# A change to a kernel

A Trainium2 kernel in Tile. Each change is traced through the code before it is run; then its result is given, and at the end why.

## The inputs

From the reference program:

~~~python
kernel_name = 'mk_metaformer_d2_conv_nhwc96_6f033f'
~~~

The reference program's inputs, by name, type and shape:

~~~text
x: float32 [1, 64, 64, 96]
L0_conv_in_proj_w: float32 [96, 384]
L0_conv_conv_w: float32 [192, 1, 3, 3]
L0_conv_conv_b: float32 [192]
L0_conv_x_proj_w: float32 [192, 38]
L0_conv_dt_proj_w: float32 [6, 192]
L0_conv_dt_proj_b: float32 [192]
L0_conv_A_log: float32 [192, 16]
L0_conv_D_skip: float32 [192]
L0_conv_out_proj_w: float32 [192, 96]
L0_conv_ln_g: float32 [192]
L0_conv_ln_b: float32 [192]
L0_ffn_W1: float32 [384, 96]
L0_ffn_b1: float32 [384]
L0_ffn_W2: float32 [96, 384]
L0_ffn_b2: float32 [96]
L1_conv_W_in: float32 [384, 96]
L1_conv_conv_w: float32 [192, 192, 3, 3]
L1_conv_conv_b: float32 [192]
L1_conv_x_proj_w: float32 [38, 192]
L1_conv_dt_proj_w: float32 [192, 6]
L1_conv_dt_proj_b: float32 [192]
L1_conv_A_logs: float32 [192, 16]
L1_conv_Ds: float32 [192]
L1_conv_W_out: float32 [96, 192]
L1_ffn_W1: float32 [384, 96]
L1_ffn_b1: float32 [384]
L1_ffn_W2: float32 [96, 384]
L1_ffn_b2: float32 [96]
~~~

## The kernel

This version passes the check below. Parts that the changes do not touch are left out, as marked.

~~~python
import math
from contextlib import ExitStack
import concourse.bass as bass
import concourse.tile as tile
from concourse import mybir
from concourse.masks import make_identity
from concourse._compat import with_exitstack
F32 = mybir.dt.float32
F16 = mybir.dt.float16
BF16 = mybir.dt.bfloat16
FP8 = mybir.dt.float8e5
I32 = mybir.dt.int32
# ... lines 13 to 15 left out
PSUM = bass.MemoryType.PSUM
DRAM = bass.MemoryType.DRAM
P = 128
HW = 64
L = HW * HW
# ... lines 21 to 23 left out
NST = 16
RANK = 6
HID = 384
CH = 512
NCH = L // CH
ROWS = CH // HW
GP = (128, 64)
GK = (16, 8)
NG, GC, NQ, NK = 6, 32, 4, 4
NS = 4
SC = L // NS
XB, XC, XW = 32, 64, 80
# ... lines 36 to 39 left out
TS = sum((n1 - n0) * t for n0, n1, t in BUCKETS)
LOG1P = (2.00000001, 0.66666322, 0.40024595, 0.27965158, 0.28157778)
def grid(ap):
    return ap.rearrange("p (a b) -> p a b", b=HW)
def cols(ap):
    return ap.rearrange("p (h w) -> p w h", w=HW)
def view(ap, order):
    return grid(ap) if order == 0 else cols(ap)
LANES = (slice(0, 64), slice(64, 128))
def place(c):
    return c % 4 // 2, c // 4 * 2 + c % 2
def chunk(c):
    return slice(c * CH, (c + 1) * CH)
def split_columns(ap):
    return ap.rearrange("p (b r w) -> p w b r", b=2, w=HW)
def by_half(ap):
    return ap.rearrange("p (w b h r) -> h p w b r", b=2, h=2, r=16)
class Net:
    def __init__(self, ctx, tc, x, out):
        self.tc, self.nc, self.out = tc, tc.nc, out
        nc = self.nc
        cp = ctx.enter_context(tc.tile_pool(name="const", bufs=1))
        rp = ctx.enter_context(tc.tile_pool(name="res", bufs=1))
        self.dram = ctx.enter_context(tc.tile_pool(name="scratch", bufs=1, space=DRAM))
# ... lines 64 to 68 left out
        self.ident = cp.tile([P, P], F32, tag="ident", name="ident")
        make_identity(nc, self.ident)
        self.identb = cp.tile([P, P], BF16, tag="identb", name="identb")
        nc.vector.tensor_copy(self.identb, self.ident)
        self.fold4 = cp.tile([P, GC], F32, tag="fold4", name="fold4")
        nc.vector.tensor_reduce(self.fold4, self.ident.rearrange("p (c q) -> p c q", q=NQ), AX.X, ALU.add)
# ... lines 75 to 85 left out
    def norm_chunk(self, pool, c, eps, dtype, name):
# ... lines 87 to 90 left out
        def spread(t):
            return t.unsqueeze(2).to_broadcast([P, 4, CD])
# ... lines 93 to 95 left out
        nc.vector.scalar_tensor_tensor(xc, spread(m), -1.0 / CD, x, ALU.mult, ALU.add)
# ... lines 97 to 102 left out
        nc.vector.tensor_tensor(xn, xc, spread(r), ALU.mult, saturate=False)
        return xn
    def to_channels(self, t, xn, ident, to, order="c (p j) -> c j p", keep=lambda instruction: None):
        nc = self.nc
        t4 = t.rearrange(order, j=4)
        for j in range(4):
            keep(nc.tensor.transpose(t4[0:CD, j, :], xn[:, j, :], ident))
        nc.scalar.copy(to, t[0:CD])
    def layer0(self, w, w1):
        nc, tc = self.nc, self.tc
        with ExitStack() as ctx:
# ... lines 114 to 121 left out
            self.bc_d = [self.scratch(f"bc0{o}", [2, NST, L]) for o in range(2)]
            self.dt_d = [self.scratch(f"dt0{g}", [P, L]) for g in range(2)]
            self.du_d = [self.scratch(f"du0{g}", [P, L]) for g in range(2)]
            self.u_d = [self.scratch(f"u0{g}", [GP[g], L]) for g in range(2)]
# ... lines 126 to 130 left out
    def weights0(self, wp, w):
# ... lines 132 to 144 left out
        self.cw = [load(f"cw{g}", w["conv_w"][g * P : (g + 1) * P, :], nc.scalar) for g in range(2)]
# ... lines 146 to 148 left out
        self.na16 = [load("na0", w["a_log0"]), wp.tile([P, NST], F32, tag="na1", name="na10")]
# ... lines 150 to 154 left out
        for t in self.na16:
            nc.scalar.activation(t, t, AF.Exp)
        self.wg, self.wb = [], []
        for to, name, at in ((self.wg, "wg", 3), (self.wb, "wb", 4)):
            for g in range(2):
                t = const(f"{name}{g}", CD)
                nc.gpsimd.tensor_scalar(t, w_out[g], self.vec[g][:, at : at + 1], None, ALU.mult)
# ... lines 162 to 164 left out
        nc.gpsimd.memset(self.gain[XB : XB + 32], 1.0 / EPS)
# ... lines 166 to 171 left out
        for r in LANES:
            nc.vector.tensor_tensor(self.dup[:, r], self.ident[:, 0:64], self.ident[:, 64:128], ALU.add)
        self.mean = const("mean", P)
        nc.gpsimd.memset(self.mean, 1.0 / DI)
        self.rows = [const(f"rows{i}", 2) for i in range(3)]
        for i, t in enumerate(self.rows):
            nc.gpsimd.memset(t, 0.0)
            for k in range(2):
                if i == 2:
                    nc.gpsimd.memset(t[LANES[k], k : k + 1], 1.0 / DI)
                elif i == k:
                    nc.gpsimd.memset(t[:, k : k + 1], 1.0 / DI)
        self.diag = []
        for g in range(2):
            t = wp.tile([P, 9, 64], F32, tag=f"diag{g}", name=f"diag{g}")
            nc.vector.tensor_tensor(
                t,
                self.dup[:, 0:64].unsqueeze(1).to_broadcast([P, 9, 64]),
                self.cw[g].unsqueeze(2).to_broadcast([P, 9, 64]),
# ... lines 191 to 193 left out
    def padded(self, li, pool):
        nc = self.nc
        pad = [pool.tile([P, HW + 2, HW + 2], F32, tag=f"pad{g}", name=f"pad{li}{g}") for g in range(2)]
        for t in pad:
            nc.gpsimd.memset(t[:, 0 : HW + 2 : HW + 1, :], 0.0)
            nc.gpsimd.memset(t[:, 1 : HW + 1, 0 : HW + 2 : HW + 1], 0.0)
        return pad
    def in_proj(self, ps, tag, xt, pad, c, name, keep=lambda instruction: None):
        nc = self.nc
        for g in range(2):
            t = ps.tile([P, CH], F32, tag=tag, name=f"in{name}{g}")
            keep(nc.tensor.matmul(t, self.w_in[:, g * P : (g + 1) * P], xt, start=True, stop=True))
            dst = pad[g][:, 1 + c * ROWS : 1 + (c + 1) * ROWS, 1 : HW + 1]
            (nc.scalar.copy if g == 0 else nc.vector.tensor_copy)(dst, grid(t))
    def front0(self, w, pad):
        nc, tc = self.nc, self.tc
        with ExitStack() as ctx:
# ... lines 211 to 217 left out
            for c in range(NCH):
                xn = self.norm_chunk(lp, c, self.eps6, F32, f"a{c}")
                self.to_channels(pe.tile([P, CH], F32, tag="e", name=f"tr0{c}"), xn, self.ident, xt[:, chunk(c)])
                self.in_proj(pm, "m", xt[:, chunk(c)], pad, c, f"0{c}")
# ... lines 222 to 226 left out
    def image(self, pad, g, rows, c, tap):
        dy, dx = divmod(tap, 3)
        return pad[g][rows, c * ROWS + dy : c * ROWS + dy + ROWS, dx : dx + HW]
    def conv_ends(self, ep, pm, pad):
        nc = self.nc
        ue = ep.tile([P, 6, TE], F32, tag="ue", name="ue")
        n = -(-TE // HW)
        ab = [[pm.tile([P, n * HW], F32, tag="m", name=f"eab{o}{way}") for way in range(2)] for o in range(2)]
        cc = [pm.tile([P, n * HW], F32, tag="m", name=f"ecc{o}") for o in range(2)]
        for turn in range(2):
            for o in range(2):
                for tap in range(9):
                    dy, dx = divmod(tap, 3)
                    def product(t, to, g, r, way):
                        at = (HW - n) * way
                        if o == 0:
                            v = pad[g][r, at + dy : at + dy + n, dx : dx + HW]
                        else:
                            v = pad[g][r, dy : dy + HW, at + dx : at + dx + n].rearrange("p h w -> p w h")
# ... lines 246 to 251 left out
        for o in range(2):
            s1 = ep.tile([P, n * HW], F32, tag="es1", name=f"es1{o}")
            nc.scalar.activation(s1, cc[o], AF.Sigmoid, bias=b1)
            for way, r in enumerate(LANES):
                def first(t):
                    return (t[:, ::-1] if way else t)[:, 0:TE]
                s0 = ep.tile([P, n * HW], F32, tag="es0", name=f"es0{o}{way}")
                nc.scalar.activation(s0, ab[o][way], AF.Sigmoid, bias=b0)
                nc.vector.scalar_tensor_tensor(
                    ue[:, 2 * o + way], first(ab[o][way]), b0, first(s0), ALU.add, ALU.mult
                )
                nc.vector.scalar_tensor_tensor(
                    ue[r, 4 + o], first(cc[o][r]), b1[r], first(s1[r]), ALU.add, ALU.mult
                )
        return ue
    def conv0(self, vp, pm, pad):
# ... lines 268 to 282 left out
        for c0 in range(0, NCH, 4):
# ... lines 284 to 297 left out
            for c in pair:
                u = finish(0, ab[c], bias[0], from_psum(0), self.y[0][:, chunk(c)], f"a{c}")
                nc.sync.dma_start(self.u_d[0][:, chunk(c)], u)
            for s, t in cc.items():
                u = finish(1, t, bias[1], from_psum(1), self.y[1][:, chunk(s)], f"c{s}")
                for h, r in enumerate(LANES):
                    nc.sync.dma_start(self.u_d[1][:, chunk(c0 + s % 2 + 2 * h)], u[r])
            for c in (c0 + 1, c0 + 3):
                acc = vp.tile([P, CH], F32, tag="acc", name=f"acc{c}")
                for tap in range(9):
                    src, by = self.image(pad, 0, slice(0, P), c, tap), self.cw[0][:, tap : tap + 1]
# ... lines 309 to 312 left out
                u = finish(0, acc, 0.0, from_sbuf, self.y[0][:, chunk(c)], f"a{c}")
                nc.sync.dma_start(self.u_d[0][:, chunk(c)], u)
    def gate0(self, vp, pm, xt, pad):
# ... lines 316 to 321 left out
        for s in range(NCH // 2):
            c0 = s // 2 * 4 + s % 2
            z1 = pm.tile([P, CH], F32, tag="m", name=f"z1{s}")
            for h, c in enumerate((c0, c0 + 2)):
                x = xt[:, chunk(c)]
# ... lines 327 to 329 left out
                silu(z0, self.sz[0][:, chunk(c)], f"a{c}")
            silu(z1, self.sz[1][:, chunk(s)], f"c{s}")
    def out_proj(self, t, y, w, c, keep=lambda instruction: None):
# ... lines 333 to 335 left out
        for j in range(4):
            at = [slice(k * CH + j, (k + 1) * CH, 4) for k in (c, s)]
            keep(nc.tensor.matmul(t[:, j, :], y[0][:, at[0]], w[0], start=True, stop=False))
            keep(nc.tensor.matmul(t[:, j, :], y[1][r, at[1]], w[1][r], start=False, stop=True))
    def scan_ends(self, ep, ps, ue):
# ... lines 341 to 346 left out
        for d in range(4):
            t = ps.tile([P, CH], F32, tag="e", name=f"xe{d}")
# ... lines 349 to 353 left out
        for i, at in enumerate((XB, XC)):
            rows = self.dram.tile([4, TS], F32, tag=f"re{i}", name=f"re{i}")
            t = tile6(f"bce{i}", TS)
            o = 0
            for n0, n1, k in BUCKETS:
                m = n1 - n0
                nc.sync.dma_start(
                    rows[:, o : o + m * k].rearrange("d (n t) -> n d t", n=m), xe[at + n0 : at + n1, :, 0:k]
                )
                o += m * k
            nc.sync.dma_start(t[:, 0:4, :], rows.unsqueeze(0).to_broadcast([P, 4, TS]))
            by_way = rows.rearrange("(o w) t -> w o t", w=2)
# ... lines 366 to 369 left out
        for j in range(3):
            t = ps.tile([P, 2, TE], F32, tag="e", name=f"de{j}")
# ... lines 372 to 379 left out
            s = slice(2 * j, 2 * j + 2)
            nc.scalar.activation(z[:, s, :], t, AF.Abs, bias=bias)
            nc.scalar.activation(dt[:, s, :], t, AF.Relu, bias=bias)
        self.softplus(ep, flat(z), flat(dt), 6 * TE, "e")
# ... lines 384 to 401 left out
        for i, (n0, n1, k) in enumerate(BUCKETS):
            m = n1 - n0
            part = (slice(None), slice(None), slice(o, o + m * k))
            for g, s in ((0, slice(0, 4)), (1, slice(4, 6))):
# ... lines 406 to 418 left out
        t = ps.tile([P, CH], F32, tag="e", name="leastt")
        nc.tensor.matmul(t[0:1, 0:P], one, self.ident, start=True, stop=True)
# ... lines 421 to 432 left out
        nc.scalar.activation(v, v, AF.Exp, scale=-1.0)
# ... lines 434 to 446 left out
    def add_ends(self, pm, x):
# ... lines 448 to 454 left out
        whole = TE // HW
        for way in range(2):
# ... lines 457 to 460 left out
            add(v[:, 0:whole, :], t[:, 0 : whole * HW].rearrange("p (w h) -> p w h", w=whole))
            add(v[:, whole, 0 : TE % HW], t[:, whole * HW : TE])
        add(y1[LANES[0], 0:TE], x[LANES[0], 4])
        add(y1[LANES[1], ::-1][:, 0:TE], x[LANES[1], 4])
        for way in range(2):
            for h, r in enumerate(LANES):
# ... lines 467 to 470 left out
                add(v[:, 0:whole], by_half(t[:, 0 : whole * HW])[k])
                add(v[:, whole, 0, :], t[:, whole * HW + 16 * k : whole * HW + 16 * k + 16])
    def scan_all(self):
        nc, tc = self.nc, self.tc
        with ExitStack() as ctx:
            up = ctx.enter_context(tc.tile_pool(name="ua", bufs=1))
            ps = ctx.enter_context(tc.tile_pool(name="ps_ua", bufs=4, space=PSUM))
            u = [up.tile([P, L], F32, tag=f"u{g}", name=f"ua{g}") for g in range(2)]
# ... lines 479 to 482 left out
            for c in range(NCH):
                h, s = place(c)
                r = LANES[h]
                nc.scalar.activation(self.y[1][r, chunk(s)], u[1][r, chunk(c)], AF.Copy, scale=self.d4[1][r])
            self.projections(0, up, ps, u)
        for g in range(2):
            self.scan_group(g)
        with tc.tile_pool(name="ps_ob", bufs=2, space=PSUM) as ps:
            for c in range(NCH):
                t = ps.tile([P, 4, CD], F32, tag="ob", name=f"ob{c}")
                self.out_proj(t, self.sz, self.wb, c)
                nc.vector.tensor_tensor(self.res[:, c], self.res[:, c], t, ALU.add)
    def projections(self, li, up, ps, u):
        nc, tc = self.nc, self.tc
        gain = self.gain
        with tc.tile_pool(name=f"pj{li}", bufs=1) as pj, tc.tile_pool(name=f"sp{li}", bufs=2) as sp:
            xd = [pj.tile([XW, L], F32, tag=f"xd{o}", name=f"xd{li}{o}") for o in range(2)]
            for o in range(2):
                for c in range(NCH):
                    t = ps.tile([P, CH], F32, tag="ps", name=f"xd{li}{o}{c}")
                    for g in range(2):
                        nc.tensor.matmul(
                            t[0:XW],
                            self.w_x[g][0 : GP[g]],
                            view(u[g][0 : GP[g], :], o)[:, c * ROWS : (c + 1) * ROWS, :],
# ... lines 508 to 510 left out
                    nc.vector.tensor_scalar(
                        xd[o][:, c * CH : (c + 1) * CH], t[0:XW], gain[0:XW], None, ALU.mult
                    )
                nc.sync.dma_start(self.bc_d[o][0], xd[o][XB : XB + NST, :])
                nc.sync.dma_start(self.bc_d[o][1], xd[o][XC : XC + NST, :])
            n = L // 4
            for g in range(2):
                bias = self.vec[g][:, 1:2]
                for q in range(4):
                    z = sp.tile([P, n], F32, tag="z", name=f"z{li}{g}{q}")
                    dt = sp.tile([P, n], F32, tag="dt", name=f"dt{li}{g}{q}")
                    for h in range(n // CH):
                        at = q * n + h * CH
                        t = ps.tile([P, CH], F32, tag="ps", name=f"dt{li}{g}{q}{h}")
                        nc.tensor.matmul(
                            t,
                            self.w_dt[:, g * P : (g + 1) * P],
                            xd[0][0:RANK, at : at + CH],
                            start=True,
                            stop=True,
                        )
                        s = slice(h * CH, (h + 1) * CH)
                        nc.scalar.activation(z[:, s], t, AF.Abs, bias=bias)
                        nc.scalar.activation(dt[:, s], t, AF.Relu, bias=bias)
                    self.softplus(sp, z, dt, n, f"{li}{g}{q}")
                    at = slice(q * n, (q + 1) * n)
                    nc.sync.dma_start(self.dt_d[g][:, at], dt)
# ... lines 538 to 544 stand in the diff
        nc.scalar.activation(zz, z, AF.Square)
        p = sp.tile([P, n], F32, tag="p", name=f"p{name}")
        nc.vector.tensor_scalar(p, zz, LOG1P[4], None, ALU.mult)
# ... lines 548 to 554 stand in the diff
        with ExitStack() as ctx:
            gp = ctx.enter_context(tc.tile_pool(name=f"sg0{g}", bufs=1))
            st = ctx.enter_context(tc.tile_pool(name=f"st0{g}", bufs=2))
            ps = ctx.enter_context(tc.tile_pool(name=f"ps_y0{g}", bufs=1, space=PSUM))
            du = gp.tile([P, L], F32, tag="du", name=f"du0{g}")
            nc.sync.dma_start(du, self.du_d[g])
            na = gp.tile([P, GK[g]], F32, tag="na", name=f"na0{g}")
            nc.scalar.activation(na, self.a_log[g], AF.Exp)
            a = gp.tile([P, GK[g]], F32, tag="a", name=f"a0{g}")
            nc.vector.tensor_scalar(a, na, -1.0, None, ALU.mult)
            s0 = gp.tile([P, L], F32, tag="s0", name=f"s00{g}")
            nc.sync.dma_start(s0, self.dt_d[g])
            s1 = gp.tile([P, L], F32, tag="s1", name=f"s10{g}")
            for o in range(2):
                self.sum_dt(s0, s1, g, o)
                acc = [ps.tile([P, CH], F32, tag=f"acc{c}", name=f"acc0{g}{o}{c}") for c in range(NCH)]
                for k in range(GK[g]):
                    b, cc = self.load_bc(0, st, g, o, k)
                    nc.gpsimd.tensor_tensor(grid(b), grid(b), view(du, o), ALU.mult)
                    hs = self.states_cumsum(st, b, (s0, s1), a[:, k : k + 1], na[:, k : k + 1], f"{g}{o}{k}")
                    nc.vector.tensor_tensor(hs, hs, cc, ALU.mult)
                    for c in range(NCH):
                        nc.tensor.matmul(
                            acc[c],
                            self.ident if g == 0 else self.dup,
                            hs[:, chunk(c)],
# ... lines 581 to 583 left out
                for c in range(NCH):
                    if g == 0:
                        y = view(self.y[0], o)[:, c * ROWS : (c + 1) * ROWS, :]
                        nc.vector.tensor_tensor(y, y, grid(acc[c]), ALU.add)
                    elif o == 0:
                        h, s = place(c)
                        y = self.y[1][LANES[h], chunk(s)]
                        nc.vector.tensor_tensor(y, y, acc[c][LANES[h]], ALU.add)
                    else:
                        for h, r in enumerate(LANES):
                            y = split_columns(self.y[1][r])[:, c * ROWS : (c + 1) * ROWS]
                            nc.vector.tensor_tensor(y, y, by_half(acc[c][r])[h], ALU.add)
    def load_bc(self, li, st, g, o, k):
        nc = self.nc
        tiles = []
        for i, tag in enumerate("bc"):
            t = st.tile([P, L], F32, tag=tag, name=f"{tag}{li}{g}{o}{k}", bufs=1)
            if g == 0:
                nc.sync.dma_start(t, self.bc_d[o][i, k : k + 1, :].to_broadcast([P, L]))
            else:
                for h in range(2):
                    row = self.bc_d[o][i, k + 8 * h : k + 8 * h + 1, :]
# ... lines 606 to 608 left out
    def sum_dt(self, s0, s1, g, o):
        nc = self.nc
        ones = self.one.to_broadcast([P, L])
        if o == 0:
            nc.scalar.copy(s1, s0)
        else:
            nc.sync.dma_start(s0, self.dt_d[g])
            nc.scalar.copy(grid(s1), cols(s0))
# ... lines 617 to 620 left out
    def states_cumsum(self, st, b, sums, a, na, name):
# ... lines 622 to 634 left out
        for i, h in enumerate(hs):
            for q in range(8):
                s = slice(q * n, (q + 1) * n)
                d = st.tile([P, n], F32, tag="d", name=f"d{name}{i}{q}")
                nc.scalar.activation(d, sums[i][:, s], AF.Exp, scale=a)
# ... lines 640 to 642 left out
    def open1(self, w):
# ... lines 644 to 649 left out
        self.cw1 = [kp.tile([P, 9, DI], F32, tag=f"cw{k}", name=f"cw1{k}") for k in range(2)]
# ... lines 651 to 687 left out
    def keep(self, instruction):
        self.tc.keep_in_program_order(instruction)
    def centred(self, s, chunks):
        nc, keep = self.nc, self.keep
        y0, y1 = self.y
        m = [self.pa.tile([P, CH], F32, tag="a", name=f"m{c}") for c in chunks]
        for t, c in zip(m, chunks):
            keep(nc.tensor.matmul(t, self.mean, y0[:, chunk(c)], start=True, stop=False))
        for t, r in zip(m, LANES):
            keep(nc.tensor.matmul(t, self.mean[r], y1[r, chunk(s)], start=False, stop=True))
        self.sq[s] = []
        for t, c, r in zip(m, chunks, LANES):
            nc.vector.tensor_tensor(y0[:, chunk(c)], y0[:, chunk(c)], t, ALU.subtract)
            nc.vector.tensor_tensor(y1[r, chunk(s)], y1[r, chunk(s)], t[r], ALU.subtract)
        for g, at in ((0, chunk(chunks[0])), (0, chunk(chunks[1])), (1, chunk(s))):
            sq = self.tp.tile([P, CH], F32, tag="sq", name=f"sq{s}{len(self.sq[s])}")
            nc.scalar.activation(sq, self.y[g][:, at], AF.Square)
            self.sq[s].append(sq)
            nc.gpsimd.tensor_tensor(self.y[g][:, at], self.y[g][:, at], self.sz[g][:, at], ALU.mult)
    def variance(self, s, chunks):
        nc = self.nc
        v = self.po.tile([2, CH], F32, tag="o", name=f"ov{s}")
        for i, sq in enumerate(self.sq.pop(s)):
            self.keep(nc.tensor.matmul(v, self.rows[i], sq, start=i == 0, stop=i == 2))
# ... lines 712 to 728 left out
    def to_layer1(self, c):
        nc = self.nc
        xt = self.tp.tile([CD, CH], F32, tag="xt1", name=f"xt1{c}")
        t = self.pt.tile([P, CH], F32, tag="t", name=f"tr1{c}")
        self.to_channels(t, self.xn.pop(c), self.ident, xt, keep=self.keep)
        nc.sync.dma_start(self.xn_d[:, chunk(c)], xt)
        self.xt[c] = xt
    def keep_in_proj(self, c):
        self.in_proj(self.pa, "a", self.xt.pop(c), self.pad1, c, f"1{c}", self.keep)
    def layer1(self, w, pool):
        nc, tc = self.nc, self.tc
        self.bc_d = [self.scratch("bc1", [2, NST, L])]
        self.dt_d = [self.scratch(f"dt1{o}", [DI, L]) for o in range(2)]
        self.du_d, self.y_d = self.scratch("du1", [DI, L]), self.scratch("y1", [DI, L])
        self.u_d = [self.scratch(f"u1{g}", [GP[g], L]) for g in range(2)]
        gp = pool.enter_context(tc.tile_pool(name="first", bufs=1))
        self.du, self.dt1 = (gp.tile([P, L], F32, tag=t, name=f"{t}s") for t in ("du", "dt1"))
        with ExitStack() as ctx:
            dp = ctx.enter_context(tc.tile_pool(name="dtc1", bufs=1))
            sp = ctx.enter_context(tc.tile_pool(name="sp1", bufs=2))
            kp = ctx.enter_context(tc.tile_pool(name="sg1", bufs=3))
# ... lines 750 to 755 stand in the diff
            u = self.conv_chunks(kp, ps, pc, up, 4)
            self.conv_pool.close()
            xp = pool.enter_context(tc.tile_pool(name="xs", bufs=1, side="right"))
            xs = [xp.tile([P, L], F32, tag=f"x{m}", name=f"x{m}s") for m in range(3)]
            self.project_chunks(sp, ps, u, 4, xs)
        return xs
    def weights1(self, up, w):
        nc = self.nc
        def load(name, src, twice=False):
            t = up.tile([P if twice else src.shape[0], src.shape[1]], F32, tag=name, name=f"{name}1")
            for r in LANES if twice else (slice(0, src.shape[0]),):
                nc.scalar.dma_start(t[r], src)
            return t
        self.w_x = [load("wx0", w["w_x"][0:P, :]), load("wx1", w["w_x"][P:DI, :], True)]
# ... lines 770 to 775 stand in the diff
        u = [up[1 - g].tile([P, L // (2 + 2 * g)], F32, tag=f"u{g}", name=f"u1{g}{c}") for g in range(2)]
        self.xd = up[1].tile([XW, L // 2], F32, tag="xd", name=f"xd1{c}")
        def image(k, rows, n, tap):
            return self.image(pad, k, rows, n, tap)
        def silu(t, to, bias, name):
            sg = kp.tile([P, CH], F32, tag="sg", name=f"sg1{name}")
            nc.scalar.activation(sg, t, AF.Sigmoid, bias=bias)
            nc.vector.scalar_tensor_tensor(to, t, bias, sg, ALU.add, ALU.mult)
        for m in range(2):
            chunks = (c + m, c + m + 2)
            out = [pc.tile([P, CH], F32, tag="cv", name=f"cv{n}") for n in chunks]
            for tap in range(9):
                for t, n in zip(out, chunks):
                    nc.tensor.matmul(
                        t, cw[0][:, tap, 0:P], image(0, slice(0, P), n, tap), start=tap == 0, stop=False
                    )
            for tap in range(9):
                for t, n, r in zip(out, chunks, LANES):
                    nc.tensor.matmul(t, cw[1][r, tap, 0:P], image(1, r, n, tap), start=False, stop=tap == 8)
            for t, n in zip(out, chunks):
                silu(t, u[0][:, chunk(n - c)], self.vec[0][:, 0:1], f"{n}")
                nc.sync.dma_start(self.u_d[0][:, chunk(n)], u[0][:, chunk(n - c)])
        out = [ps.tile([P, CH], F32, tag="cw", name=f"cw{c}{m}") for m in range(2)]
        for tap in range(9):
            for m in range(2):
                for h, to in enumerate(LANES):
                    nc.tensor.matmul(
                        out[m][to],
                        cw[0][:, tap, P:DI],
                        image(0, slice(0, P), c + m + 2 * h, tap),
                        start=tap == 0,
                        stop=False,
                    )
        for tap in range(9):
            for m, r in enumerate(LANES):
                for h, to in enumerate(LANES):
                    nc.tensor.matmul(
                        out[m][to],
                        cw[1][r, tap, P:DI],
                        image(1, r, c + m + 2 * h, tap),
                        start=False,
                        stop=tap == 8,
                    )
        for m in range(2):
            silu(out[m], u[1][:, chunk(m)], self.vec[1][:, 0:1], f"w{c}{m}")
            for h, r in enumerate(LANES):
                nc.sync.dma_start(self.u_d[1][:, chunk(c + m + 2 * h)], u[1][r, chunk(m)])
        return u
    def project_chunks(self, sp, ps, u, c, xs=None):
        nc, keep = self.nc, self.keep
        n = 2 * CH
        dma = nc.sync.dma_start
# ... lines 828 to 855 stand in the diff
                t = ps.tile([P, CH], F32, tag="ps", name=f"dt1{c}{i}{m}")
                for h in range(1 + g):
                    r = LANES[h] if g else slice(0, P)
                    nc.tensor.matmul(
                        t[r],
                        self.w_dt[:, g * P : g * P + r.stop - r.start],
                        self.xd[0:RANK, chunk(first + m + 2 * h)],
                        start=True,
                        stop=True,
                    )
# ... lines 866 to 895 stand in the diff
    def decays(self, pool):
        nc = self.nc
        t = pool.tile([P, NG, NK], F32, tag="a6", name="a6")
        for q in range(NQ):
            to = t[q:P:NQ]
            nc.scalar.dma_start(
                to[:, 0:4, :], self.a_log_d[0].rearrange("(g c) n -> c g n", c=GC)[:, :, NK * q : NK * q + NK]
            )
# ... lines 904 to 911 stand in the diff
            row = self.bc_d[0][0, NQ * q + k : NQ * q + k + 1, part]
            self.keep(self.nc.sync.dma_start(x[q:P:NQ, part], row.to_broadcast([GC, part.stop - part.start])))
    def scans(self, xs, out):
        nc, tc, keep = self.nc, self.tc, self.keep
        with ExitStack() as ctx:
            gp = ctx.enter_context(tc.tile_pool(name="gate1", bufs=1))
            hp = ctx.enter_context(tc.tile_pool(name="hc1", bufs=1))
            pq = ctx.enter_context(tc.tile_pool(name="ps_acc", bufs=1, space=PSUM))
            ph = ctx.enter_context(tc.tile_pool(name="ps_hs", bufs=2, space=PSUM))
            hh = ctx.enter_context(tc.tile_pool(name="hh", bufs=1))
            inner = ctx.enter_context(ExitStack())
            st = [inner.enter_context(tc.tile_pool(name=t, bufs=1)) for t in ("dt0", "h1", "xw")]
            pa = inner.enter_context(tc.tile_pool(name="ps_da", bufs=2, space=PSUM))
            nb = NCH // NQ
            passes = [(g, k) for g in range(NG) for k in range(NK)]
            n, ns = len(passes), 4 * NS
            last = n - 1
            part = [slice(j * SC, (j + 1) * SC) for j in range(NS)]
            hs, h0 = (hh.tile([P, L], F32, tag=t, name=f"{t}s") for t in ("hs", "h0"))
            dt0, h1, xw = (p.tile([P, L], F32, tag=t, name=f"{t}s") for p, t in zip(st, ("dt0", "h1", "xw")))
            du, dt1 = self.du, self.dt1
            dts = [dt0, dt1]
            cs = [hp.tile([P, SC], F32, tag=f"c{m}", name=f"c{m}s") for m in range(2)]
            hcs = [hp.tile([P, SC], F32, tag=f"hc{m}", name=f"hc{m}s") for m in range(3)]
            gu, gz = (gp.tile([P, nb, CH], F32, tag=t, name=f"{t}s") for t in ("gu", "gz"))
            turn = [(list(range(NS)), list(range(NS))[::-1]), (list(range(NS))[::-1], list(range(NS)))]
            def slot(i, s):
                way = s // NS % 2
                return 1 - s // (2 * NS), way, (i + way) % 2 == 1, turn[i % 2][way][s % NS]
            das, accs, sums = {}, {}, {}
            def quarters(t, rows):
                for q in range(NQ):
                    keep(nc.sync.dma_start(t[q:P:NQ], rows(q)))
            def load_dt(g, o, first=0, end=NS):
                s = slice(first * SC, end * SC)
                quarters(dts[o][:, s], lambda q: self.dt_d[o][GC * g : GC * g + GC, s])
            def load_du(g, first=0, end=NS):
                s = slice(first * SC, end * SC)
                quarters(du[:, s], lambda q: self.du_d[GC * g : GC * g + GC, s])
            def times_c_by(i, a):
                return du[:, part[a]] if i == last else cs[a % 2]
            def load_c(i, a):
                g, k = passes[i]
                s = part[turn[i % 2][1][a]]
                quarters(
                    times_c_by(i, a),
                    lambda q: self.bc_d[0][1, NQ * q + k : NQ * q + k + 1, s].to_broadcast([GC, SC]),
                )
            def times_b(i, j):
                x = xs[i % 3][:, part[j]]
                keep(nc.gpsimd.tensor_tensor(x, x, du[:, part[j]], ALU.mult))
            def permute(i, a, copy=nc.scalar.copy):
                j = turn[i % 2][0][a]
                w = slice(j * HW // NS, (j + 1) * HW // NS)
                keep(copy(grid(xw)[:, w, :], cols(xs[i % 3])[:, w, :]))
            def decay(i, s):
                g, k = passes[i]
                o, way, back, j = slot(i, s)
                if s % (2 * NS) == NS:
                    das[i, s] = das[i, s - 1]
                    return
                das[i, s] = pa.tile([P, SC], F32, tag="da", name=f"da{i}_{s}")
                keep(nc.scalar.activation(das[i, s], dts[o][:, part[j]], AF.Exp, scale=self.a6[:, g, k : k + 1]))
            def scan(i, s):
                o, way, back, j = slot(i, s)
                x = (xs[i % 3], xw)[o]
# ... lines 978 to 981 left out
                at = (j + 1) * SC if back else j * SC - 1
                start = 0.0 if s % NS == 0 else h[:, at : at + 1]
                keep(nc.vector.tensor_tensor_scan(to, da, x, start, ALU.mult, ALU.add))
            def add_columns(i, a):
                j = turn[i % 2][1][a]
                w = slice(j * HW // NS, (j + 1) * HW // NS)
                keep(nc.gpsimd.tensor_tensor(cols(hs)[:, w, :], grid(h1)[:, w, :], grid(xw)[:, w, :], ALU.add))
            def add_all(i, a, halves=(0, 1)):
                j = turn[i % 2][1][a]
                for h in (0,) if (i, a, halves) == (last, 1, (0, 1)) else halves:
                    m = j * (SC // CH) + h
                    t = ph.tile([P, CH], F32, tag="hs", name=f"hs{i}_{m}")
                    for x in (hs, h0, xs[i % 3]):
                        keep(nc.tensor.matmul(t, self.ident, x[:, chunk(m)], start=x is hs, stop=x is xs[i % 3]))
                    sums[i, m] = t
            def fetch(i, a, h):
                j = turn[i % 2][1][a]
                to = hcs[(NS * i + a) % 3][:, h * CH : (h + 1) * CH]
                keep(nc.scalar.copy(to, sums.pop((i, j * (SC // CH) + h))))
            def times_c(i, a):
                t = hcs[(NS * i + a) % 3]
                keep(nc.gpsimd.tensor_tensor(t, t, times_c_by(i, a), ALU.mult))
            def sum_states(i, a):
# ... lines 1005 to 1008 left out
                for h in range(SC // CH):
                    b, q = divmod(j * (SC // CH) + h, NQ)
                    src = hcs[(NS * i + a) % 3][:, h * CH : (h + 1) * CH]
                    to = accs[g][GC * q : GC * q + GC, b, :]
                    keep(nc.tensor.matmul(to, self.fold4, src, start=k == 0, stop=k == NK - 1))
            def by_quarter(t, g):
                return t[GC * g : GC * g + GC, :].rearrange("c (b q t) -> q c b t", q=NQ, t=CH)
            def ends_group(i):
                return passes[i][1] == NK - 1 and i < last
            def load_gate(i, late):
                g, k = passes[i]
                if k < NK - 1 or late != (i == last):
                    return
                u = by_quarter(self.u_d[0], g) if g < 4 else by_quarter(self.u_d[1], g - 4)
                for q in range(NQ):
                    keep(nc.sync.dma_start(gu[GC * q : GC * q + GC], u[q]))
            half = CH // 2
            xn = self.xn_d.rearrange("d (b q e t) -> b e d q t", q=NQ, e=2, t=half)
            xz = gu.rearrange("p b (q t) -> p (b q) t", t=half)
            halves = [slice(e * half, (e + 1) * half) for e in range(2)]
            wz, zt = {}, {}
            def load_z(g, b, e):
                if (b, e) == (0, 0):
                    wz[g] = gp.tile([CD, GC], F32, tag="wz", name=f"wz{g}")
                    keep(nc.sync.dma_start(wz[g], self.w_z[:, GC * g : GC * g + GC]))
                keep(nc.sync.dma_start(xz[0:CD], xn[b][e]))
            def product_z(g, b, e):
                t = ph.tile([P, CH], F32, tag="hs", name=f"z{g}{b}{e}")[:, 0:half]
                for q in range(NQ):
                    keep(nc.tensor.matmul(t[GC * q : GC * q + GC], wz[g], xz[0:CD, q], start=True, stop=True))
# ... lines 1039 to 1041 left out
            def tanh_z(g, b, e):
                t, to = zt.pop((g, b, e)), tanh_of(b, e)
                keep(nc.scalar.copy(gz[:, b, halves[e]], t))
# ... lines 1045 to 1049 left out
            def skip(i):
# ... lines 1051 to 1053 left out
            def fetch_y(i):
                if ends_group(i):
                    t = hcs[(NS * i + NS) % 3].rearrange("p (b t) -> p b t", t=CH)
                    keep(nc.scalar.copy(t, accs[passes[i][0]]))
                    keep(nc.gpsimd.tensor_tensor(gu, gu, t, ALU.add))
            def store(i):
                if ends_group(i):
                    keep(nc.gpsimd.tensor_tensor(gu, gu, gz, ALU.mult))
                    to = by_quarter(self.y_d, passes[i][0])
                    for q in range(NQ):
                        keep(nc.sync.dma_start(to[q], gu[GC * q : GC * q + GC]))
            early, inputs, partial, taken = {}, {}, {}, {}
            def load_y(f, m):
                rows = (slice(0, P), slice(P, P + GC))[f]
                if f == 0 or m == 0:
                    self.ye = gp.tile([P, CH], F32, tag="ye", name=f"ye{f}{m}")
                to = slice(GC * (m % 3), GC * (m % 3) + GC) if f else slice(0, P)
                inputs[f, m] = self.ye[to], self.tail_w[f][to]
                keep(nc.sync.dma_start(self.ye[to], self.y_d[rows, chunk(m)]))
# ... lines 1073 to 1079 left out
            def early_fetch(f, m):
                taken[f, m] = gp.tile([P, 4, CD], F32, tag="et", name=f"et{f}{m}")
                keep(nc.scalar.copy(taken[f, m], partial.pop((f, m))))
            def early_add(f, m):
                keep(nc.gpsimd.tensor_tensor(self.res[:, m], self.res[:, m], taken.pop((f, m)), ALU.add))
            for f, i0, spots in (
                (0, n - 7, ((4, 8, 10, 12), (8, 11, 13, 14))),
                (1, n - 3, ((4, 8, 10, 12), (5, 9, 12, 13), (8, 11, 13, 14))),
            ):
                for m in range(NCH):
                    i, s = divmod(m, len(spots))
                    for do, at_slot in zip((load_y, early_out, early_fetch, early_add), spots[s]):
                        early.setdefault((i0 + i, at_slot), []).append((do, (f, m)))
            def gate(i, a):
                g, k = passes[i]
                b, q = divmod(turn[i % 2][1][a] * (SC // CH), NQ)
                r = slice(GC * q, GC * q + 2 * GC)
                keep(
                    nc.vector.scalar_tensor_tensor(
                        gu[r, b], gu[r, b], self.d4g[r, g : g + 1], accs[g][r, b], ALU.mult, ALU.add
                    )
                )
                keep(nc.vector.tensor_tensor(gu[r, b], gu[r, b], gz[r, b], ALU.mult))
            for g in range(NG):
                for b in range(2):
                    for e in range(2):
                        for f, s in zip((load_z, product_z, tanh_z, silu_z), ((0, 7, 8, 9), (7, 12, 13, 14))[e]):
                            early.setdefault((NK * g + 1 + b, s), []).append((f, (g, b, e)))
            plan = {}
            def spots(f, *slots):
                for a, s in enumerate(slots):
                    plan.setdefault(s, []).append((f, (a,)))
            spots(times_b, -20, -19, -16, -14)
            spots(permute, -7, -6, -5, -4)
            spots(add_columns, 5, 6, 7, 8)
            spots(add_all, 13, 15, 18, 20)
# ... lines 1116 to 1123 stand in the diff
            spots(load_c, 10, 12, 18, 21)
            load_dt(0, 0)
            for j in range(2):
                times_b(1, j)
            permute(0, 0, nc.vector.tensor_copy)
            decay(0, 0)
            permute(0, 1)
            for s in range(2):
                early.setdefault((0, s), []).append((permute, (0, 2 + s)))
            early.setdefault((0, 14), []).append((self.tail_weights, (gp,)))
            for i in range(n):
                g, k = passes[i]
                for s in range(ns):
                    scan(i, s)
                    if s + 1 < ns:
                        decay(i, s + 1)
                    elif i < last:
                        decay(i + 1, 0)
                    for d in (1, 0, -1, -2):
                        for f, args in plan.get(d * ns + s, []):
                            if i == last and f is load_c and d == 0:
                                continue
                            if 0 <= i - d < n and (i - d > 0 or f not in (times_b, permute)):
# ... lines 1147 to 1149 left out
                    if i == last and s in (1, 3, 5, 7):
                        load_c(i, s // 2)
                    if s == 5 and i + 2 < n:
                        self.load_b(passes[i + 2][1], xs[(i + 2) % 3], slice(0, L))
# ... lines 1154 to 1161 left out
            def direct(a):
                s = part[turn[last % 2][1][a]]
                t = hcs[(NS * last + a) % 3]
                keep(nc.vector.tensor_tensor(t, h0[:, s], xs[last % 3][:, s], ALU.add))
                keep(nc.vector.tensor_tensor(t, t, hs[:, s], ALU.add))
            def run(f, *args):
                return lambda: f(last, *args)
            rest = {
                0: (
                    [run(fetch, 0, 1), run(times_c, 0), run(fetch, 1, 0), run(sum_states, 0)]
                    + [run(add_all, 1, (1,)), run(fetch, 1, 1), run(times_c, 1), run(gate, 0)],
                    [lambda: direct(2), run(times_c, 2), run(sum_states, 1)],
                ),
                1: ([], [run(gate, 1)]),
                2: ([], [lambda: direct(3), run(times_c, 3), run(sum_states, 2)]),
                3: ([], [run(gate, 2), run(sum_states, 3)]),
                5: ([], [run(gate, 3)]),
            }
            self.tail(ctx, ph, gu, out, turn[last % 2][1], rest)
    def tail(self, ctx, ph, y, out, parts, rest):
        nc, tc, keep = self.nc, self.tc, self.keep
# ... lines 1183 to 1188 left out
        order = [j * (NCH // NS) + h for j in parts for h in range(NCH // NS)]
# ... lines 1190 to 1192 left out
        def spread(t):
            return t.unsqueeze(2).to_broadcast([P, 4, CD])
        def mixed(c):
            o = po.tile([P, 4, CD], F32, tag="o", name=f"o1{c}")
            b, q = divmod(c, NQ)
            r = slice(GC * q, GC * q + GC)
# ... lines 1199 to 1205 left out
            keep(nc.vector.scalar_tensor_tensor(xc[c], spread(m), -1.0 / CD, x, ALU.mult, ALU.add))
# ... lines 1207 to 1213 left out
        def normed(c):
# ... lines 1215 to 1217 left out
            keep(nc.vector.tensor_tensor(xq, xc.pop(c), spread(r), ALU.mult, saturate=False))
            xb[c] = tile3("xb", c, [P, 4, CD], BF16)
            keep(nc.gpsimd.tensor_copy(xb[c], xq))
        def turned(c):
# ... lines 1222 to 1226 left out
            keep(nc.scalar.copy(xt[c], t[0:CD]))
        def up(c, m):
# ... lines 1229 to 1231 left out
        def rounded(c, m):
            h = tile3(f"h16{m}", c, [P, CH], F16)
            keep(nc.scalar.copy(h, hid[c, m]))
# ... lines 1235 to 1243 left out
        def down(c):
            o = po.tile([P, 4, CD], F32, tag="o", name=f"of1{c}")
            h = [hid.pop((c, m)) for m in range(nm)]
            for j in range(4):
                for m in range(nm):
                    at = slice(j * P, (j + 1) * P)
                    keep(nc.tensor.matmul(o[:, j, :], h[m][:, at], w2[:, m, :], start=m == 0, stop=m == nm - 1))
            hid[c] = o
        def brought(c):
            o16[c] = tile3("o16", c, [P, 4, CD], F16)
            keep(nc.scalar.copy(o16[c], hid.pop(c)))
# ... lines 1255 to 1263 left out
        for s in range(-3, NCH + 1):
            new, mid, next_, old, done = (pick(s + d) for d in (3, 2, 1, 0, -1))
            steps = [
# ... lines 1267 to 1270 left out
                (next_, lambda c: (up(c, 0), rounded(c, 0), up(c, 1), rounded(c, 1))),
# ... lines 1272 to 1275 left out
                (next_, lambda c: (up(c, 2), rounded(c, 2))),
# ... lines 1277 to 1288 left out
    def tail_weights(self, pool):
        nc, w, keep = self.nc, self.w1, self.keep
# ... lines 1291 to 1293 left out
        for q in range(NQ):
            r = slice(GC * q, GC * q + GC)
            for i in (1, 2):
                keep(nc.sync.dma_start(self.tail_w[i][r], w["w_out"][P + GC * (i - 1) : P + GC * i, :]))
            keep(nc.sync.dma_start(self.d4g[r], w["vec"][0:DI, 2:3].rearrange("(g c) o -> c (g o)", c=GC)))
# ... lines 1299 to 1301 left out
    def mlp_weights(self, pool, li, w):
# ... lines 1303 to 1316 left out
        with tc.tile_pool(name=f"fw{li}", bufs=1, side="right") as raw:
# ... lines 1318 to 1333 left out
    def mlp_up(self, li, c):
# ... lines 1335 to 1338 left out
        for m in range(HID // P):
# ... lines 1340 to 1342 left out
            nc.scalar.copy(h16, a)
# ... lines 1344 to 1350 left out
    def mlp_down(self, li, c):
# ... lines 1352 to 1364 left out
        nc.scalar.copy(o16, o)
# ... lines 1366 to 1378 left out
def _layout(inputs):
# ... lines 1380 to 1384 left out
    for li in range(2):
# ... lines 1386 to 1398 left out
        wide[:, XB : XB + NST] = w_x[:, RANK : RANK + NST]
        wide[:, XC : XC + NST] = w_x[:, RANK + NST :]
# ... lines 1401 to 1415 left out
def kernel(**inputs):
# ... lines 1417 to 1431 left out
    return r.results[0]["out"].reshape(1, HW, HW, CD)
~~~

## The check

Each version is built for the chip and then run in the instruction-level simulator with its race detector on. The run must end, and the outputs must be finite and agree with the reference within bounds. A version can fail by a data race, a semaphore race, a deadlock, NaN or inf, wrong values, a read of memory that it has not written, or a refusal by the build. The simulator fills memory that was never written with NaN and refuses most reads of bytes that still belong to an earlier tile. Tile gives a tile its slot at its first write; tiles of one tag take their slots in the order in which the code first writes them, while other ready work may be reordered; a deadlock over slots is found when the kernel is built.

## Change 1, to the kernel above

~~~diff
--- before.py
+++ after.py
@@ -538,7 +538,7 @@
                     du = u[g][:, at]
                     nc.gpsimd.tensor_tensor(du, du, dt, ALU.mult)
                     nc.sync.dma_start(self.du_d[g][:, at], du)
-    def softplus(self, sp, z, dt, n, name):
+    def softplus(self, sp, z, dt, n, name, last=None):
         nc = self.nc
         nc.scalar.activation(z, z, AF.Sigmoid, bias=self.nln2, scale=-1.0)
         zz = sp.tile([P, n], F32, tag="zz", name=f"zz{name}")
@@ -548,7 +548,7 @@
         for i in (3, 2, 1):
             nc.vector.scalar_tensor_tensor(p, p, LOG1P[i], zz, ALU.add, ALU.mult)
         nc.vector.scalar_tensor_tensor(p, p, LOG1P[0], z, ALU.add, ALU.mult)
-        nc.vector.tensor_tensor(dt, dt, p, ALU.add)
+        (last or nc.vector).tensor_tensor(dt, dt, p, ALU.add)
         return p
     def scan_group(self, g):
         nc, tc = self.nc, self.tc
@@ -750,6 +750,7 @@
             up = [ctx.enter_context(tc.tile_pool(name=f"u1{i}", bufs=1)) for i in range(2)]
             ps = ctx.enter_context(tc.tile_pool(name="ps_b1", bufs=2, space=PSUM))
             pc = ctx.enter_context(tc.tile_pool(name="ps_c1", bufs=4, space=PSUM))
+            self.ps_once = ps
             self.dtc = [dp.tile([GP[g], L], F32, tag=f"dtc{g}", name=f"dtc{g}") for g in range(2)]
             self.weights1(up[1], w)
             self.project_chunks(sp, ps, self.conv_chunks(kp, ps, pc, up, 0), 0)
@@ -770,6 +771,10 @@
         self.w_dt = load("w_dt", w["w_dt"])
         self.vec = [load(f"vec{g}", w["vec"][g * P : (g + 1) * P, :]) for g in range(2)]
         self.w_z = w["w_in"][:, 2 * P : 2 * P + DI]
+        t = self.ps_once.tile([P, CH], F32, tag="ps", name="spread4p")[0:GC, 0:P]
+        nc.tensor.matmul(t, self.fold4, self.ident, start=True, stop=True)
+        self.spread4 = up.tile([GC, P], F32, tag="spread4", name="spread4")
+        nc.scalar.copy(self.spread4, t)
     def conv_chunks(self, kp, ps, pc, up, c):
         nc = self.nc
         cw, pad = self.cw1, self.pad1
@@ -828,28 +833,40 @@
         half = (slice(0, L // 2), slice(L // 2, L))
         here = half[c // 4]
         if xs:
-            self.load_b(0, xs[0], half[0])
-        for k in range(4):
+            for k in range(2):
+                self.load_b(k, xs[k], half[0])
+        def x_proj(k):
             h, s = place(k)
             r = LANES[h]
             t = ps.tile([P, CH], F32, tag="ps", name=f"xd1{c}{k}")
             nc.tensor.matmul(t[0:XW], self.w_x[0], u[0][:, chunk(k)], start=True, stop=False)
             nc.tensor.matmul(t[0:XW], self.w_x[1][r], u[1][r, chunk(s)], start=False, stop=True)
             nc.scalar.copy(self.xd[:, chunk(k)], t[0:XW])
-        for i in range(2):
-            keep(dma(self.bc_d[0][i, :, here], self.xd[(XB, XC)[i] : (XB, XC)[i] + NST]))
-        if xs:
-            self.load_b(0, xs[0], half[1])
         def times_b(j):
             s = slice(j * SC, (j + 1) * SC)
             keep(nc.gpsimd.tensor_tensor(xs[0][:, s], xs[0][:, s], self.du[:, s], ALU.mult))
         def spread(to, rows):
             for q in range(NQ):
                 keep(dma(to[q:P:NQ], rows[0:GC]))
+        def by_column(g, dt, k, pieces):
+            to = self.dtc[g].rearrange("p (w h) -> p w h", w=HW)[:, :, k * ROWS : k * ROWS + 2 * ROWS]
+            dt = dt.rearrange("p (h w) -> p w h", w=HW)
+            copy = nc.gpsimd.tensor_copy if xs and g else nc.scalar.copy
+            for j in range(pieces):
+                w = slice(j * HW // pieces, (j + 1) * HW // pieces)
+                keep(copy(to[:, w], dt[:, w]))
         for i in range(3):
             g = i // 2
             first = 0 if g else 2 * i
             bias = self.vec[g][:, 1:2]
+            if i < 2:
+                x_proj(2 * i)
+                x_proj(2 * i + 1)
+            if i == 1:
+                for k in range(2):
+                    keep(dma(self.bc_d[0][k, :, here], self.xd[(XB, XC)[k] : (XB, XC)[k] + NST]))
+                if xs:
+                    self.load_b(0, xs[0], half[1])
             z = sp.tile([P, n], F32, tag="z", name=f"z1{c}{i}")
             dt = sp.tile([P, n], F32, tag="dt", name=f"dt1{c}{i}")
             for m in range(2):
@@ -866,30 +883,39 @@
                 s = slice(m * CH, (m + 1) * CH)
                 nc.scalar.activation(z[:, s], t, AF.Abs, bias=bias)
                 nc.scalar.activation(dt[:, s], t, AF.Relu, bias=bias)
-            du = self.softplus(sp, z, dt, n, f"1{c}{i}")
-            if xs and i != 1:
-                for j in (3,) if i else (0, 1):
-                    times_b(j)
+            du = self.softplus(sp, z, dt, n, f"1{c}{i}", nc.gpsimd if i == 2 else nc.vector)
+            if xs and i == 0:
+                times_b(0)
+                times_b(1)
+            elif xs and i == 2:
+                keep(nc.scalar.activation(self.a6, self.a6, AF.Exp))
+                keep(nc.gpsimd.tensor_scalar(self.a6, self.a6, -1.0, None, ALU.mult))
+            if xs and i == 1:
+                by_column(0, dt, c + first, 4)
+                spread(self.dt1[:, 0:SC], self.dtc[0][:, 0:SC])
             keep(nc.gpsimd.tensor_tensor(du, u[g][:, first * CH : first * CH + n], dt, ALU.mult))
-            if xs and i == 1:
-                times_b(2)
+            if xs and i < 2:
+                for m in range(2):
+                    t = ps.tile([P, CH], F32, tag="cw", name=f"du4{i}{m}")
+                    nc.tensor.matmul(t, self.spread4, du[0:GC, chunk(m)], start=True, stop=True)
+                    x = xs[0][:, chunk(c + first + m)]
+                    keep(nc.vector.tensor_tensor(x, x, t, ALU.mult))
             for h in range(1 + g):
                 r = LANES[h] if g else slice(0, P)
                 to = slice(g * P, g * P + r.stop - r.start)
                 k = c + first + 2 * h
-                s = slice(k * CH, k * CH + n)
-                by_column = self.dtc[g].rearrange("p (w h) -> p w h", w=HW)[:, :, k * ROWS : k * ROWS + 2 * ROWS]
-                keep(nc.scalar.copy(by_column, dt[r].rearrange("p (h w) -> p w h", w=HW)))
-                keep(dma(self.dt_d[0][to, s], dt[r]))
+                at = slice(k * CH, k * CH + n)
+                if g == 0:
+                    spread(self.du[:, at], du)
                 if xs and i == 1:
-                    self.load_b(1, xs[1], slice(0, L))
-                if g == 0:
-                    spread(self.du[:, s], du)
-                at = slice(0, GP[1]) if g else slice(GC, P)
-                keep(dma(self.du_d[g * P + at.start : g * P + at.stop, s], du[r if g else at]))
-            if xs and i == 1:
-                for s in (slice(0, SC), slice(SC, L)):
-                    spread(self.dt1[:, s], self.dtc[0][:, s])
+                    for j in range(1, NS):
+                        spread(self.dt1[:, j * SC : (j + 1) * SC], self.dtc[0][:, j * SC : (j + 1) * SC])
+                    self.load_b(1, xs[1], half[1])
+                else:
+                    by_column(g, dt[r], k, 1)
+                keep(dma(self.dt_d[0][to, at], dt[r]))
+                rows = slice(0, GP[1]) if g else slice(GC, P)
+                keep(dma(self.du_d[g * P + rows.start : g * P + rows.stop, at], du[r if g else rows]))
         if xs:
             keep(dma(self.dt_d[1][GC:P], self.dtc[0][GC:P]))
             keep(dma(self.dt_d[1][P:DI], self.dtc[1]))
@@ -904,8 +930,6 @@
             at = slice(64 * (q // 2), 64 * (q // 2) + 64)
             k = slice(NK * (q % 2), NK * (q % 2) + NK)
             nc.scalar.dma_start(to[:, 4:6, :], self.a_log_d[1][at, k].rearrange("(g c) n -> c g n", c=GC))
-        nc.scalar.activation(t, t, AF.Exp)
-        nc.vector.tensor_scalar(t, t, -1.0, None, ALU.mult)
         self.a6 = t
     def load_b(self, k, x, part):
         for q in range(NQ):
@@ -1116,8 +1140,8 @@
             for m, s in enumerate((15, 16, 17, 19, 20, 21, 23, 24)):
                 plan.setdefault(s, []).append((fetch, divmod(m, 2)))
             spots(times_c, 17, 20, 25, 26)
-            spots(sum_states, 18, 21, 26, 27)
-            for f, s in ((skip, 19), (fetch_y, 29), (store, 30)):
+            spots(sum_states, 18, 21, 28, 29)
+            for f, s in ((skip, 19), (fetch_y, 30), (store, 31)):
                 plan.setdefault(s, []).append((f, ()))
             for late, s in ((False, 8), (True, 10)):
                 plan.setdefault(s, []).append((load_gate, (late,)))
~~~

### Trace

**Step 1. The diff, hunk by hunk.**
- `softplus`: gains `last`; the final add into `dt` may run on GpSimd.
- `layer1`: stores the `ps_b1` pool as `self.ps_once`.
- `weights1`: a `ps` PSUM tile `[0:32, 0:128]`, a matmul of `fold4` by `ident`, and a new SBUF tile `spread4` [32, 128].
- `project_chunks`, head: half 0 of `xs[0]` and `xs[1]` is loaded. `x_proj` becomes a function, called in pairs at i = 0 and i = 1. The `bc_d` stores and `load_b(0, xs[0], half[1])` move into i == 1.
- `project_chunks`, body: `by_column` is a helper. `a6` is finished at i == 2. For i < 2, PSUM tiles of tag `cw` multiply `xs[0]`. The `dt1` spreads and `load_b(1, ...)` move.
- `decays`: loses its Exp and its negation.
- Plan: `sum_states` at 28 and 29, `fetch_y` at 30, `store` at 31.

**Step 2. softplus.** `last` receives an engine object from `project_chunks`. The other printed calls take None and keep `nc.vector`. For i == 2, `dt` and `p` are both SBUF tiles, which GpSimd may access. The add precedes the GpSimd product reading `dt`; Tile supplies the wait.

**Step 3. spread4.** `fold4` sums identity columns in groups of four, so `fold4[p, c]` is 1 when p // 4 == c. The product `fold4.T @ ident` is [32, 128] with `spread4[c, p] = 1` for p // 4 == c. ScalarE copies it out of PSUM as F32. Later `spread4.T @ du[0:32]` gives row p the value `du[p // 4]`, which is what `to[q:P:NQ] <- rows[0:GC]` places. Contraction rows start at 0 in both operands, and 512 fp32 columns fill exactly one bank. The mathematics of the replacement is correct.

**Step 4. PSUM banks.** Do the new tiles need more banks? `ps_b1` has two buffers for each of `ps` and `cw`: four banks. `ps_c1` has four buffers of `cv`: four banks. The sum is eight of eight. `spread4p` uses `ps`, and `du4` uses the existing `cw`, at the same 2 KiB size. The previous `cw` holders are read by `silu` earlier in program order, so their slots can be released. No bank is added.

**Step 5. x_proj in pairs.** With GP = (128, 64), `place(0)` = (0, 0), `place(1)` = (0, 1), `place(2)` = (1, 0), `place(3)` = (1, 1). At i = 0, `first` is 0 and the dt matmuls read `xd` chunks 0 and 1, written by `x_proj(0)` and `x_proj(1)`. At i = 1 they read chunks 2 and 3, written just before. At i = 2, g = 1 and h is 0 or 1, so chunks 0 to 3 all exist. The `bc_d` stores come at i == 1, after all four chunks have been written, so the `xd` rows they send are complete.

**Step 6. Who writes xs[0] before the new multiply?** The second call passes c = 4 and `xs`. `half[0]` is columns 0 to 2047, chunks 0 to 3; `half[1]` is columns 2048 to 4095, chunks 4 to 7. The first loads are `self.load_b(k, xs[k], half[0])`, covering chunks 0 to 3 only.

Trip i = 0: `first = 0`. `times_b(0)` and `times_b(1)` touch columns 0 to 2047, which are loaded; `self.du` there comes from the c = 0 call. Then `if xs and i < 2` runs with `x = xs[0][:, chunk(c + first + m)]`, that is chunk(4) and chunk(5), columns 2048 to 3071. The instruction `tensor_tensor(x, x, t, ALU.mult)` reads them.

Trip i = 1 is where `self.load_b(0, xs[0], half[1])` is first issued. Its `if i == 1` stands inside the loop, after the whole of trip 0. In the old code this load preceded the loop.

**Step 7. Could another line fill those columns, or could the scheduler move the load ahead?** The three `xs` tiles are created in `layer1` immediately before `project_chunks(sp, ps, u, 4, xs)`. No printed line between writes them. The initial loop loads only `half[0]`, and `load_b(1, ...)` targets `xs[1]`. The load at i == 1 is traced after the multiply and overlaps its output, so it must wait for the multiply rather than overtake it. Tile therefore fixes the wrong order instead of repairing it. The bytes in columns 2048 to 3071 of `xs[0]` are either never written or remain from the tiles of the closed `conv_pool`. This read happens on every schedule. If it were allowed, the following load would also overwrite the product, leaving B without its du factor for part 2; later `times_b` skips passes with i - d = 0.

**Step 8. Trip i = 1.** `first = 2` gives chunks 6 and 7, read after the moved load of `half[1]`. This trip is sound; only trip 0 is broken.

**Step 9. dt1 and the column copies.** At i == 1, `by_column(0, dt, 6, 4)` completes columns w in four pieces, the h positions 48 to 63. The rest of `dtc[0]` came from c = 0 and from i = 0, so the `spread` of `dtc[0]` reads written data. For g = 1, `nc.gpsimd.tensor_copy` takes `dt[64:128]` to `dtc[1]` at partitions 0 to 63. The Trainium skill gives core k its own 16 partitions for ordinary compute but does not say whether such a shift is refused; this stays a lesser doubt.

**Step 10. a6.** The Exp and negation move to i == 2, needing `self.a6` beforehand. The call to `decays` is in unprinted lines, so its position is not judged.

**Step 11. Plan.** `sum_states` for a = 2, 3 now comes after `times_c` at 25 and 26, and `fetch_y` at 30 follows the last sum at 29. `store` at 31 follows it. For a = 2 the source buffer is `(4i + 2) % 3`, next used by a = 1 of the following pass, `(4i + 5) % 3`, whose `fetch` comes at slots 17 and 19 of that pass, far after 28. For a = 3 the next use is later still. `fetch_y` uses `(4i + 4) % 3`, the slot of a = 0 of the next pass, first fetched at 15 there, that is 31 in slots counted by half pass. The pass is 16 slots long, so slot 31 equals next-pass slot 15: `fetch_y` at 30 stays ahead of that fetch, but its reader, the add, is ordered by Tile in any case.

**Step 12. Weighing.** The certain fault is the read of `xs[0]` columns 2048 to 3071 at i = 0, before any load. Wrong values would follow only if the read were permitted. The GpSimd partition shift and the place of `decays` are unproved. The forecast is a refused read of unwritten or stale bytes.

Verdict before the run: it reads memory that it has not written, or goes out of bounds (chance of passing: 3 in 100).

### Result

The version read memory that it had not written, or went out of bounds.

~~~text
RuntimeError: Attempt to read data for sbuf tensor x0s_6504 (id: 1427) accessed memory that's potentially conflicting with
  - pad10_5023 (line 196, id: 1185)
~~~

## Trying a fix

Steps 6 and 7 found this fault: `x0s` is `xs[0]`, and `pad10`, allocated on line 196, is the earlier pad whose bytes it still holds. Trip 0 needs chunks 4 and 5 stored and loaded first, so the repair pairs stores and loads with each `x_proj` pair.

~~~diff
--- before.py
+++ after.py
@@ -832,5 +832,4 @@
         dma = nc.sync.dma_start
         half = (slice(0, L // 2), slice(L // 2, L))
-        here = half[c // 4]
         if xs:
             for k in range(2):
@@ -863,9 +862,10 @@
                 x_proj(2 * i)
                 x_proj(2 * i + 1)
-            if i == 1:
+                here = slice(c * CH + i * n, c * CH + (i + 1) * n)
                 for k in range(2):
-                    keep(dma(self.bc_d[0][k, :, here], self.xd[(XB, XC)[k] : (XB, XC)[k] + NST]))
+                    rows = self.xd[(XB, XC)[k] : (XB, XC)[k] + NST, i * n : (i + 1) * n]
+                    keep(dma(self.bc_d[0][k, :, here], rows))
                 if xs:
-                    self.load_b(0, xs[0], half[1])
+                    self.load_b(0, xs[0], here)
             z = sp.tile([P, n], F32, tag="z", name=f"z1{c}{i}")
             dt = sp.tile([P, n], F32, tag="dt", name=f"dt1{c}{i}")
~~~

Trip 0 now stores and loads columns 2048 to 3071, and trip 1 columns 3072 to 4095, each before its multiply. Every `xd` column sent has just been written, and `load_b(1, xs[1], half[1])` still follows all stores. No tile or bank is added, only smaller transfers. The main remaining risks are a fault hidden so far in the unprinted placing of `decays` or in the GpSimd copy that shifts partitions. Chance of passing: 85 in 100.

The patched version passed the check.

The run confirms that the refused read is gone and that nothing it hid fails this check; the patched version was not run on a chip. The patch cures the fault and keeps the pairing. The `bc_d` stores per call rise from two to four, and the `load_b` calls for `half[1]` of `xs[0]` from one to two. Moving trip 0's multiplies behind the load in trip 1 would by the code be another repair; it was not run.

## Why change 1 failed

The deciding rule is the simulator's refusal of a read of an earlier tile's bytes, together with the program order in the code. Before the change, the load of `half[1]` stood ahead of the loop, so every multiply followed it.

By the code a chip would be harmed (not run): the product comes from stale bytes, the late load overwrites it with B lacking the `du` factor, and the plan skips `times_b` for pass 0.

The trace in hindsight. The forecast before the first run was right. Step 6 decided it and holds, and step 7 rightly excluded reordering as a rescue. In step 11 the words "counted by half pass" are a slip: slot 31 counts single slots from the start of pass `i`, as that step's next sentence uses it. Step 10 left the place of `decays` unjudged, and step 9 left the GpSimd copy from partitions 64 to 127 into `dtc[1]` open. The patched version keeps both, so the check accepts them; for the chip that settles nothing.

To carry over. When a load is moved into a later trip of a loop, or a read of what it loads is added to an earlier trip, compute the columns each trip reads and check that their load stands before that read, starting with trip 0.
